# Graph message-passing layer with edge attention and hyperbolic output projection

A Trainium2 kernel in Tile, and a series of changes to it. Each change is traced through the code, then its result is given.

`window_path` handles N = 6250 nodes of F = 128 features and walks the edges in groups of `GE` = 1024, each cut into windows of `WE` = 256 and blocks of 128. For each block VectorE counts in `rank` how many earlier edges of the block share the same source id, and GpSimd then adds the edge attributes into the DRAM tables `t_src` by indirect DMA, at a row formed from rank and node so that no row repeats within one DMA. The tables are cleared from `zrow` before the edge loop, and a loop near the end reads every rank's section through `tabs`. TensorE, ScalarE and VectorE compute messages, node updates, attention and the final norms. Tile orders engines and DMAs by the recorded accesses to each tile, and `badc` gathers flags for inputs beyond the path's limits, which end in `bad`.

## The inputs

The reference program's inputs, by name, type and shape:

~~~text
x: float32 [6250, 128]
src: int32 [100000]
dst: int32 [100000]
edge_attr_128: float32 [100000, 128]
edge_attr_16: float32 [100000, 16]
edge_weight: float32 [100000]
L0_gnn_Wm1: float32 [306, 128]
L0_gnn_bm1: float32 [128]
L0_gnn_Wm2: float32 [128, 128]
L0_gnn_bm2: float32 [128]
L0_gnn_Wm3: float32 [128, 128]
L0_gnn_bm3: float32 [128]
L0_gnn_Wu1: float32 [256, 128]
L0_gnn_bu1: float32 [128]
L0_gnn_Wu2: float32 [128, 128]
L0_gnn_bu2: float32 [128]
L0_gnn_Wi1: float32 [128, 128]
L0_gnn_bi1: float32 [128]
L0_gnn_Wi2: float32 [128, 128]
L0_gnn_bi2: float32 [128]
L1_gnn_att_w: float32 [1, 384]
L1_gnn_att_b: float32 [1]
~~~

## The kernel

This version passes the check below. Parts that the changes do not touch are left out, as marked.

~~~python
from contextlib import ExitStack
import concourse.bass as bass
import concourse.tile as tile
from concourse import mybir
from concourse.masks import make_identity
from concourse._compat import with_exitstack
F32 = mybir.dt.float32
I32 = mybir.dt.int32
AF = mybir.ActivationFunctionType
OP = mybir.AluOpType
AX = mybir.AxisListType
PSUM = bass.MemoryType.PSUM
DRAM = bass.MemoryType.DRAM
P = 128
RADIAL = 50
CUTOFF = 10.0
MIN_NORM = 1e-15
CLIP = 1.0 - 1e-07
MAXNORM = 1.0 - 0.004
LN_EPS = 1e-5
BF16 = mybir.dt.bfloat16
ET = mybir.EngineType
# ... lines 23 to 48 left out
):
    nc = tc.nc
    N, F = x.shape
    E = src.shape[0]
    NB = (N + P - 1) // P
    NFULL = N // P
    NREM = N - NFULL * P
    CE = 8
    GE = P * CE
    NGF = E // GE
    TAIL = E - NGF * GE
    TP, TCE = 112, 6
    assert F == P and TAIL == TP * TCE and 0 < NREM < P
    NG = NGF + 1
    GROUPS = [(g * GE, P, CE) for g in range(NGF)] + [(NGF * GE, TP, TCE)]
    RW = 2 * F + 1
    ROWS = 50 * P
    assert ROWS >= N + P
    KR = 64
    STEP = CUTOFF / (RADIAL - 1)
    COEFF = -0.5 / STEP ** 2
    dram = ctx.enter_context(tc.tile_pool(name="dram", bufs=1, space=DRAM))
    p_src = dram.tile([NB * P, F], F32, name="p_src")
    p_dst = dram.tile([NB * P, F], F32, name="p_dst")
    t_dst = [dram.tile([ROWS, RW], F32, name=f"t_dst{i}") for i in range(2)]
    t_src = [dram.tile([ROWS, F], F32, name=f"t_src{i}") for i in range(2)]
    row_id = dram.tile([2, E], F32, name="row_id")
    row_lo = dram.tile([2, E], F32, name="row_lo")
    const = ctx.enter_context(tc.tile_pool(name="const", bufs=1))
    ident = const.tile([P, P], F32, name="ident")
    make_identity(nc, ident)
    ones = const.tile([1, 4 * P], F32, name="ones")
    nc.vector.memset(ones, 1.0)
    part = const.tile([P, 1], F32, name="part")
    nc.gpsimd.iota(part, pattern=[[0, 1]], base=0, channel_multiplier=1,
                   allow_small_or_imprecise_dtypes=True)
    dump = const.tile([P, 1], F32, name="dump")
    nc.vector.tensor_scalar(dump, part, float(N), None, op0=OP.add)
    noff = const.tile([KR, 1], F32, name="noff")
    nc.vector.tensor_scalar(noff, part[:KR], -STEP, None, op0=OP.mult)
    cols = const.tile([P, P], F32, name="cols")
    nc.gpsimd.iota(cols, pattern=[[1, P]], base=0, channel_multiplier=0,
                   allow_small_or_imprecise_dtypes=True)
    before = const.tile([P, P], F32, name="before")
    nc.vector.tensor_scalar(before, cols, part, None, op0=OP.is_lt)
    eps = const.tile([P, 1], F32, name="eps")
    nc.vector.memset(eps, LN_EPS)
    def weight(w, name):
        t = const.tile([P, F], F32, name=name)
        nc.scalar.dma_start(t, w)
        return t
    def column(b, name):
        t = const.tile([F, 1], F32, name=name)
        nc.scalar.dma_start(t, b[:, None])
        return t
    def row(b, name):
        t = const.tile([1, F], F32, name=name)
        nc.scalar.dma_start(t, b[None, :])
        return t
    wm1n = const.tile([P, 2, F], F32, name="wm1n")
    nc.scalar.dma_start(wm1n, Wm1[:2 * F].rearrange("(s k) f -> k s f", s=2))
    wm1r = const.tile([KR, F], F32, name="wm1r")
# ... lines 111 to 125 left out
    bm2r = const.tile([1, 4, F], F32, name="bm2r")
    for i in range(4):
        nc.scalar.dma_start(bm2r[:, i], bm2[None, :])
    attw = const.tile([P, 3, F], F32, name="attw")
    nc.scalar.dma_start(attw, att_w.rearrange("o (s f) -> o s f", s=3).to_broadcast([P, 3, F]))
    attb = const.tile([P, 1], F32, name="attb")
    nc.scalar.dma_start(attb, att_b[None, :].to_broadcast([P, 1]))
    keep = ctx.enter_context(tc.tile_pool(name="keep", bufs=1))
    xT = keep.tile([F, NB, P], F32, name="xT")
    idc = keep.tile([P, 2, NG, CE], I32, name="idc")
    idf = keep.tile([P, 2, NG, CE], F32, name="idf")
    lof = keep.tile([P, NG, CE], F32, name="lof")
    hif = keep.tile([P, 2, NG, CE], F32, name="hif")
    ew3 = keep.tile([P, NG, CE], F32, name="ew3")
    with tc.tile_pool(name="init", bufs=1) as init, \
            tc.tile_pool(name="initw", bufs=3) as initw, \
            tc.tile_pool(name="initp", bufs=2, space=PSUM) as initp:
# ... lines 143 to 146 left out
        x_sb = init.tile([P, NB, F], F32, name="x_sb")
# ... lines 148 to 150 left out
        RP = 80
        raw = init.tile([RP, 2, E // RP], I32, name="raw")
        for s, v in enumerate((src, dst)):
            nc.sync.dma_start(raw[:, s], v.rearrange("(p c) -> p c", p=RP))
        rawlo = init.tile([RP, 2, E // RP], I32, name="rawlo")
        nc.vector.tensor_single_scalar(rawlo, raw, P - 1, OP.bitwise_and)
        for t, r in ((raw, row_id), (rawlo, row_lo)):
            rf = init.tile([RP, 2, E // RP], F32, name="rf", bufs=2)
# ... lines 159 to 161 left out
        part_i = init.tile([P, 2, NG, CE], I32, name="part_i")
        nc.vector.tensor_single_scalar(part_i, idc, 7, OP.arith_shift_right)
        nc.vector.tensor_copy(hif, part_i)
        lo_i = init.tile([P, NG, CE], I32, name="lo_i")
        nc.vector.tensor_single_scalar(lo_i, idc[:, 0], P - 1, OP.bitwise_and)
        nc.vector.tensor_copy(lof, lo_i)
        zero = init.tile([P, 3200], F32, name="zero")
# ... lines 169 to 174 left out
        for b0 in range(0, NB, 4):
            nb = min(4, NB - b0)
            pt = initp.tile([F, 4, P], F32, name="pt")
# ... lines 178 to 180 left out
            pj = initp.tile([P, 4, 2, F], F32, name="pj")
            for i in range(nb):
                nc.tensor.matmul(pj[:, i], lhsT=xT[:, b0 + i], rhs=wm1n, start=True, stop=True)
            pj_sb = initw.tile([P, 4, 2, F], F32, name="pj_sb")
# ... lines 185 to 188 left out
    with tc.tile_pool(name="eload", bufs=2) as eload, \
            tc.tile_pool(name="egat", bufs=3) as egat, \
            tc.tile_pool(name="ework", bufs=2) as ework, \
            tc.tile_pool(name="eout", bufs=6) as eout, \
            tc.tile_pool(name="ep1", bufs=2, space=PSUM) as ep1, \
            tc.tile_pool(name="ep2", bufs=2, space=PSUM) as ep2, \
            tc.tile_pool(name="ep3", bufs=3, space=PSUM) as ep3:
        state = {}
        def fetch(g):
            e0, n, C = GROUPS[g]
            ne = n * C
            vals = egat.tile([P, CE, RW], F32, name="vals")
# ... lines 201 to 203 left out
            ids = eload.tile([P, 2, GE], F32, name="ids")
            nc.sync.dma_start(ids[:n, :, :ne], row_id[:, e0:e0 + ne].partition_broadcast(n))
            dist = eload.tile([KR, GE], F32, name="dist")
            nc.sync.dma_start(dist[:, :ne], edge_weight[e0:e0 + ne].partition_broadcast(KR))
            ga = egat.tile([P, CE, F], F32, name="ga")
            gb = egat.tile([P, CE, F], F32, name="gb")
# ... lines 210 to 214 left out
            same = ework.tile([P, 2, CE, P], F32, name="same")
# ... lines 216 to 219 left out
            earlier = ework.tile([P, 2, CE, P], F32, name="earlier", bufs=1)
            dup = ework.tile([P, 2, CE], F32, name="dup")
# ... lines 222 to 225 left out
            to = ework.tile([P, 2, CE], F32, name="to")
            nc.vector.tensor_scalar(to[:n, :, :C], col, -1.0, dump[:n], op0=OP.mult, op1=OP.add)
            nc.vector.tensor_mul(to[:n, :, :C], to[:n, :, :C], dup[:n, :, :C])
            rows = ework.tile([P, 2, CE], I32, name="rows")
            nc.vector.tensor_add(rows[:n, :, :C], to[:n, :, :C], col)
            rbf = ework.tile([KR, CE, P], F32, name="rbf")
# ... lines 232 to 235 left out
        def messages(g):
            e0, n, C = GROUPS[g]
            vals, ga, gb, same, rows, rbf = state.pop(g)
            prod = ework.tile([P, CE, F], F32, name="prod", bufs=1)
# ... lines 240 to 243 left out
            h1 = ework.tile([F, CE, P], F32, name="h1")
            for c0 in range(0, C, 4):
                cc = min(4, C - c0)
                pa = ep1.tile([F, 4, P], F32, name="pa")
# ... lines 248 to 253 left out
                pb = ep2.tile([P, 4, F], F32, name="pb")
# ... lines 255 to 260 left out
            for c in range(C):
                ps = ep3.tile([P, RW + F], F32, name="ps")
# ... lines 263 to 266 left out
                sums = eout.tile([P, RW + F], F32, name="sums")
# ... lines 268 to 282 left out
    node = ctx.enter_context(tc.tile_pool(name="node", bufs=1))
    x1 = node.tile([P, NB, F], F32, name="x1")
    sup = node.tile([P, NB, F], F32, name="sup")
    mv = node.tile([P, NB, 2], F32, name="mv")
    a_t = node.tile([P, 2, NB], F32, name="a_t")
    s_log = node.tile([P, NB], F32, name="s_log")
    stat = ctx.enter_context(tc.tile_pool(name="stat", bufs=1))
    def layernorm(t, tag):
        for b in range(NB):
            st = stat.tile([P, 6], F32, name="st", bufs=4)
            nc.vector.bn_stats(st, t[:, b])
            nc.vector.bn_aggr(mv[:, b], st)
        rstd = stat.tile([P, NB], F32, name="rstd")
        nc.scalar.activation(rstd, mv[:, :, 1], AF.Sqrt, bias=eps)
        nc.vector.reciprocal(rstd, rstd)
        for b in range(NB):
            nc.vector.tensor_scalar(t[:, b], t[:, b], mv[:, b, 0:1], rstd[:, b:b + 1],
                                    op0=OP.subtract, op1=OP.mult)
    CB = 7
    assert NB % CB == 0
    with tc.tile_pool(name="nload", bufs=2) as nload, \
            tc.tile_pool(name="nwork", bufs=2) as nwork, \
            tc.tile_pool(name="np", bufs=1, space=PSUM) as npp:
        for b0 in range(0, NB, 4):
            nb = min(4, NB - b0)
            rs = slice(b0 * P, (b0 + nb) * P)
            agg = nload.tile([P, 4, RW], F32, name="agg")
            agg2 = nload.tile([P, 4, RW], F32, name="agg2")
# ... lines 311 to 313 left out
            rc = nwork.tile([P, 4], F32, name="rc")
# ... lines 315 to 318 left out
            pt = npp.tile([F, 4, P], F32, name="pt", bufs=2)
            pc = npp.tile([1, 4, P], F32, name="pc")
# ... lines 321 to 323 left out
            aT = nwork.tile([F, 4, P], F32, name="aT")
            nc.scalar.copy(aT[:, :nb], pt[:, :nb])
            cT = nwork.tile([1, 4, P], F32, name="cT")
            nc.vector.tensor_copy(cT[:, :nb], pc[:, :nb])
            po = npp.tile([F, 4, P], F32, name="po")
            nc.tensor.matmul(po[:, :nb], lhsT=wm3, rhs=aT[:, :nb], start=True, stop=False)
            nc.tensor.matmul(po[:, :nb], lhsT=bm3r, rhs=cT[:, :nb], start=False, stop=True)
            oT = nwork.tile([F, 4, P], F32, name="oT")
            nc.vector.tensor_copy(oT[:, :nb], po[:, :nb])
            pu = npp.tile([F, 4, P], F32, name="pu")
            nc.tensor.matmul(pu[:, :nb], lhsT=wu1a, rhs=xT[:, b0:b0 + nb], start=True, stop=False)
            nc.tensor.matmul(pu[:, :nb], lhsT=wu1b, rhs=oT[:, :nb], start=False, stop=True)
            u1 = nwork.tile([F, 4, P], F32, name="u1")
            nc.scalar.activation(u1[:, :nb], pu[:, :nb], AF.Silu, bias=bu1c)
            pv = npp.tile([F, 4, P], F32, name="pv")
            nc.tensor.matmul(pv[:, :nb], lhsT=wu2, rhs=u1[:, :nb], start=True, stop=True)
            u2 = nwork.tile([F, 4, P], F32, name="u2")
            nc.vector.tensor_scalar(u2[:, :nb], pv[:, :nb], bu2c, None, op0=OP.add)
            pw = npp.tile([F, 4, P], F32, name="pw")
            nc.tensor.matmul(pw[:, :nb], lhsT=wi1, rhs=u2[:, :nb], start=True, stop=True)
            u3 = nwork.tile([F, 4, P], F32, name="u3")
            nc.scalar.activation(u3[:, :nb], pw[:, :nb], AF.Silu, bias=bi1c)
            py = npp.tile([P, 4, F], F32, name="py")
# ... lines 347 to 352 left out
        n2 = stat.tile([P, NB], F32, name="n2")
        for b0 in range(0, NB, CB):
            xb = x1[:, b0:b0 + CB]
            for other, to in ((xb, n2), (attw[:, 0:1].to_broadcast([P, CB, F]), a_t[:, 0]),
                              (attw[:, 1:2].to_broadcast([P, CB, F]), a_t[:, 1])):
                sq = nwork.tile([P, CB, F], F32, name="sq")
                nc.vector.tensor_mul(sq, xb, other)
                nc.vector.tensor_reduce(to[:, b0:b0 + CB], sq, AX.X, OP.add)
        pn = stat.tile([P, NB], F32, name="pn")
        nc.scalar.activation(pn, n2, AF.Sqrt)
        nc.vector.tensor_scalar(pn, pn, MIN_NORM, None, op0=OP.max)
        y = stat.tile([P, NB], F32, name="y")
        nc.vector.tensor_scalar(y, pn, CLIP, None, op0=OP.min)
        lp = stat.tile([P, NB], F32, name="lp")
        lm = stat.tile([P, NB], F32, name="lm")
# ... lines 368 to 371 left out
        y2 = stat.tile([P, NB], F32, name="y2")
        se = stat.tile([P, NB], F32, name="se")
# ... lines 374 to 380 left out
        near = stat.tile([P, NB], F32, name="near")
# ... lines 382 to 388 left out
    att_sum = node.tile([P, 2, NB], F32, name="att_sum")
    with tc.tile_pool(name="aload", bufs=2) as aload, \
            tc.tile_pool(name="awork", bufs=2) as awork, \
            tc.tile_pool(name="ap1", bufs=3, space=PSUM) as ap1, \
            tc.tile_pool(name="ap2", bufs=1, space=PSUM) as ap2:
        pS = ap2.tile([P, 2, NB], F32, name="pS")
        for g, (e0, n, C) in enumerate(GROUPS):
            ne = n * C
            los = aload.tile([P, 2, GE], F32, name="los")
            nc.sync.dma_start(los[:, :, :ne], row_lo[:, e0:e0 + ne].partition_broadcast(P))
            ohT = awork.tile([P, 2, CE, P], F32, name="ohT")
# ... lines 400 to 402 left out
            hot = awork.tile([P, CE, 3, NB], F32, name="hot")
# ... lines 404 to 407 left out
            lo = awork.tile([P, CE, P], F32, name="lo")
# ... lines 409 to 411 left out
            pg = ap1.tile([P, CE, 2, 64], F32, name="pg")
# ... lines 413 to 416 left out
            pick = awork.tile([P, CE, 2, NB], F32, name="pick")
            nc.vector.tensor_mul(pick[:n, :C], pg[:n, :C, :, :NB], hot[:n, :C, 0:2])
            lg = awork.tile([P, CE], F32, name="lg")
# ... lines 420 to 429 left out
    with tc.tile_pool(name="fload", bufs=3) as fload, tc.tile_pool(name="fwork", bufs=2) as fwork:
        rc = stat.tile([P, NB], F32, name="rc")
        nc.vector.tensor_scalar(rc, att_sum[:, 0], 1.0, None, op0=OP.max)
        nc.vector.reciprocal(rc, rc)
        f1 = stat.tile([P, NB], F32, name="f1")
        nc.vector.tensor_scalar(f1, att_sum[:, 1], 1.0, None, op0=OP.add)
        nc.vector.tensor_mul(f1, f1, s_log)
        n2 = stat.tile([P, NB], F32, name="n2b")
        for b0 in range(0, NB, CB):
            sl = slice(b0, b0 + CB)
            fa = fload.tile([P, CB, F], F32, name="fa")
            fb = fload.tile([P, CB, F], F32, name="fb")
# ... lines 442 to 446 left out
            xs = fwork.tile([P, CB, F], F32, name="xs")
            nc.vector.tensor_mul(xs, x1[:, sl], f1[:, sl, None].to_broadcast([P, CB, F]))
            nc.vector.tensor_add(sup[:, sl], sup[:, sl], xs)
            sq = fwork.tile([P, CB, F], F32, name="sq2")
            nc.vector.tensor_mul(sq, sup[:, sl], sup[:, sl])
            nc.vector.tensor_reduce(n2[:, sl], sq, AX.X, OP.add)
        nrm = stat.tile([P, NB], F32, name="nrm")
        nc.scalar.activation(nrm, n2, AF.Sqrt)
        un = stat.tile([P, NB], F32, name="un")
        nc.vector.tensor_scalar(un, nrm, MIN_NORM, None, op0=OP.max)
        fac = stat.tile([P, NB], F32, name="fac")
# ... lines 458 to 460 left out
        xn = stat.tile([P, NB], F32, name="xn")
# ... lines 462 to 473 left out
W = 64
WE = 256
RK = 4
NT = 2
# ... lines 478 to 503 left out
):
    nc = tc.nc
    with tc.tile_pool(name="verdict", bufs=1) as verdict:
        bad = verdict.tile([1, 1], I32, name="bad")
# ... lines 508 to 515 left out
def window_path(ctx, tc, bad, x, src, dst, edge_attr, edge_weight, Wm1, bm1, Wm2, bm2, Wm3, bm3,
                Wu1, bu1, Wu2, bu2, Wi1, bi1, Wi2, bi2, att_w, att_b, out):
    nc = tc.nc
    N, F = x.shape
    E = src.shape[0]
    NB = (N + P - 1) // P
    NFULL = N // P
    NREM = N - NFULL * P
    ROWS = 50 * P
    RROWS = ROWS + P
    KR = 64
    STEP = CUTOFF / (RADIAL - 1)
    COEFF = -0.5 / STEP ** 2
    GE = 4 * WE
    NG = (E + GE - 1) // GE
    NWIN = (E + WE - 1) // WE
    LAST = E - (NWIN - 1) * WE
    TAIL = E - (NG - 1) * GE
    assert F == P and 0 < NREM < P and LAST % 2 == 0 and LAST < WE and WE - LAST <= E
    assert N + GE - TAIL + (NG * 4 - NWIN) * 0 > 0 and N + WE - LAST <= ROWS and NG <= P
    LP = LAST // 2
    def windows(g):
        return min(4, NWIN - 4 * g)
    dram = ctx.enter_context(tc.tile_pool(name="dram", bufs=1, space=DRAM))
    p_src = dram.tile([ROWS, F], F32, name="p_src")
    p_dst = dram.tile([ROWS, F], F32, name="p_dst")
    t_src = [dram.tile([RK * RROWS, F], F32, name=f"t_src{i}") for i in range(NT)]
    x_t = dram.tile([F, NB, P], F32, name="x_t")
    row_lo = dram.tile([2, NG, GE], BF16, name="row_lo")
    const = ctx.enter_context(tc.tile_pool(name="const", bufs=1))
    ident = const.tile([P, P], F32, name="ident")
    make_identity(nc, ident)
    part = const.tile([P, 1], F32, name="part")
    nc.gpsimd.iota(part, pattern=[[0, 1]], base=0, channel_multiplier=1,
                   allow_small_or_imprecise_dtypes=True)
    dump = const.tile([P, 1], F32, name="dump")
    nc.vector.tensor_scalar(dump, part, float(RK * RROWS - P), None, op0=OP.add)
    cols = const.tile([P, P], F32, name="cols")
    nc.gpsimd.iota(cols, pattern=[[1, P]], base=0, channel_multiplier=0,
                   allow_small_or_imprecise_dtypes=True)
    pads = const.tile([1, GE - TAIL], I32, name="pads")
    nc.gpsimd.iota(pads, pattern=[[1, GE - TAIL]], base=N, channel_multiplier=0)
    negs = const.tile([1, GE - TAIL], I32, name="negs")
    nc.vector.memset(negs, -1)
    cols_b = const.tile([P, P], BF16, name="cols_b")
    nc.vector.tensor_copy(cols_b, cols)
    ones = const.tile([1, P], F32, name="ones")
    nc.vector.memset(ones, 1.0)
    ones_b = const.tile([P, P], BF16, name="ones_b")
    nc.vector.memset(ones_b, 1.0)
    before = const.tile([P, P], BF16, name="before")
    nc.vector.tensor_scalar(before, cols, part, None, op0=OP.is_lt)
    eps = const.tile([P, 1], F32, name="eps")
    nc.vector.memset(eps, LN_EPS)
    noff = const.tile([P, 1], F32, name="noff")
    nc.vector.tensor_scalar(noff, part, -float(KR), -STEP, op0=OP.add, op1=OP.mult)
    def weight(w, name):
        t = const.tile([P, F], F32, name=name)
        nc.scalar.dma_start(t, w)
        return t
    def column(b, name):
        t = const.tile([F, 1], F32, name=name)
        nc.scalar.dma_start(t, b[:, None])
        return t
    def row(b, name):
        t = const.tile([1, F], F32, name=name)
        nc.scalar.dma_start(t, b[None, :])
        return t
    wm1n = const.tile([P, 2, F], F32, name="wm1n")
    nc.scalar.dma_start(wm1n, Wm1[:2 * F].rearrange("(s k) f -> k s f", s=2))
    NL = 8
    lws = []
    for i in range(NL):
        lw = const.tile([P, F], F32, name=f"lw{i}")
# ... lines 590 to 594 left out
    bm2x = const.tile([P, F], F32, name="bm2x")
    nc.scalar.dma_start(bm2x, bm2[None, :].to_broadcast([P, F]))
    bm2p = const.tile([P, 4, F], BF16, name="bm2p")
    ones3 = const.tile([P, P], BF16, name="ones3")
    third = const.tile([P, P], F32, name="third")
    nc.vector.tensor_scalar(third, part.to_broadcast([P, P]), 3.0, None, op0=OP.is_lt)
    nc.vector.tensor_copy(ones3, third)
    def split3(pool, t, shape, tag):
        parts = []
        for i in range(3):
            b = pool.tile(shape, BF16, name=f"{tag}{i}")
            nc.vector.tensor_copy(b, t)
            if i < 2:
                nc.vector.tensor_sub(t, t, b)
            parts.append(b)
        return parts
# ... lines 611 to 621 left out
    attw = const.tile([P, 3, F], F32, name="attw")
    nc.scalar.dma_start(attw, att_w.rearrange("o (s f) -> o s f", s=3).to_broadcast([P, 3, F]))
    attb = const.tile([P, 1], F32, name="attb")
    nc.scalar.dma_start(attb, att_b[None, :].to_broadcast([P, 1]))
    keep = ctx.enter_context(tc.tile_pool(name="keep", bufs=1))
    src_i = keep.tile([P, 8, NG], I32, name="src_i")
    src_f = keep.tile([P, 8, NG], F32, name="src_f")
    row_f = keep.tile([P, 8, NG], F32, name="row_f")
    rel = keep.tile([P, 8, NG], F32, name="rel")
    hif = keep.tile([P, 2, 8, NG], F32, name="hif")
    lof = keep.tile([P, 8, NG], F32, name="lof")
    rank = keep.tile([P, 8, NG], F32, name="rank")
    ew3 = keep.tile([P, 8, NG], F32, name="ew3")
    nodeid = keep.tile([P, 4, NG], F32, name="nodeid")
    base_i = keep.tile([1, 4, NG], I32, name="base_i")
    badc = keep.tile([P, 1], F32, name="badc")
    acc = keep.tile([P, 3, ROWS], F32, name="acc")
# ... lines 639 to 641 left out
    with tc.tile_pool(name="init", bufs=1) as init, \
            tc.tile_pool(name="initw", bufs=2) as initw, \
            tc.tile_pool(name="initp", bufs=2, space=PSUM) as initp:
        for lo in range(0, NB, 7):
            hi = min(lo + 7, NB)
            x_sb = initw.tile([P, 7, F], F32, name="x_sb")
# ... lines 648 to 654 left out
            for b0 in range(lo, hi, 4):
                nb = min(4, hi - b0)
                pt = initp.tile([F, 4, P], F32, name="pt")
                for i in range(nb):
                    nc.tensor.transpose(pt[:, i], x_sb[:, b0 - lo + i], ident)
                xT = initw.tile([F, 4, P], F32, name="xT")
                nc.vector.tensor_copy(xT[:, :nb], pt[:, :nb])
                nc.scalar.dma_start(x_t[:, b0:b0 + nb], xT[:, :nb])
                pj = initp.tile([P, 4, 2, F], F32, name="pj")
                for i in range(nb):
                    nc.tensor.matmul(pj[:, i], lhsT=xT[:, i], rhs=wm1n, start=True, stop=True)
                pj_sb = initw.tile([P, 4, 2, F], F32, name="pj_sb")
# ... lines 667 to 670 left out
        zrow = init.tile([P, 10 * F], F32, name="zrow")
# ... lines 672 to 674 left out
        raw = init.tile([NG, 2, GE], I32, name="raw")
        for s, v in enumerate((src, dst)):
            nc.scalar.dma_start(raw[:NG - 1, s], v[:(NG - 1) * GE].rearrange("(g e) -> g e", e=GE))
            nc.scalar.dma_start(raw[NG - 1:, s, :TAIL], v[None, (NG - 1) * GE:])
            nc.scalar.dma_start(raw[NG - 1:, s, TAIL:], (pads, negs)[s])
        rawf = init.tile([NG, 2, GE], F32, name="rawf")
        nc.vector.tensor_copy(rawf, raw)
        dw = rawf[:, 1].rearrange("g (k e) -> g k e", e=WE)
        mx = init.tile([NG, 4], F32, name="mx")
        nc.vector.tensor_reduce(mx, dw, AX.X, OP.max)
        gone = init.tile([NG, 4, WE], F32, name="gone")
        nc.vector.tensor_scalar(gone, dw, 0.0, 1e6, op0=OP.is_lt, op1=OP.mult)
        nc.vector.tensor_add(gone, gone, dw)
        base = init.tile([NG, 4], F32, name="base")
        nc.vector.tensor_reduce(base, gone, AX.X, OP.min)
        nc.vector.tensor_sub(mx, mx, base)
        nc.vector.tensor_scalar(base, base, 0.0, float(ROWS - W), op0=OP.max, op1=OP.min)
        wide = init.tile([NG, 1], F32, name="wide")
        nc.vector.tensor_reduce(wide, mx, AX.X, OP.max)
        nc.vector.tensor_scalar(badc[:NG], wide, float(W), None, op0=OP.is_ge)
        pbase = initp.tile([P, 4, P], F32, name="pt")
        basex = init.tile([NG, 4, P], F32, name="basex")
# ... lines 697 to 700 left out
        nc.vector.tensor_copy(base_i, pbase[:1, :, :NG])
        nc.vector.tensor_scalar(nodeid, pbase[:, :, :NG], part, None, op0=OP.add)
        baseb = init.tile([P, 4, NG], F32, name="baseb")
        nc.vector.tensor_copy(baseb, pbase[:, :, :NG])
        dst_i = init.tile([P, 8, NG], I32, name="dst_i")
        for s, t in enumerate((src_i, dst_i)):
            for h in range(2):
                pi = initp.tile([P, 4, P], F32, name="pt")
                for j in range(4):
                    k, c = divmod(4 * h + j, 2)
                    nc.tensor.transpose(
                        pi[:, j, :NG],
                        rawf[:, s].rearrange("g (k p c) -> g k c p", k=4, c=2)[:, k, c],
                        ident[:NG, :NG])
                nc.vector.tensor_copy(t[:, 4 * h:4 * h + 4], pi[:, :, :NG])
# ... lines 716 to 721 left out
        ti = init.tile([P, 8, NG], I32, name="ti")
# ... lines 723 to 726 left out
        nc.vector.tensor_copy(lof, ti)
        nc.vector.tensor_scalar(row_f, lof, float(ROWS // P), None, op0=OP.mult)
        nc.vector.tensor_add(row_f, row_f, hif[:, 0])
        nc.vector.tensor_single_scalar(raw, raw, P - 1, OP.bitwise_and)
        for s in range(2):
            rb = init.tile([NG, 4, 2, P], BF16, name="rb", bufs=2)
            nc.vector.tensor_copy(rb, raw[:, s].rearrange("g (k p c) -> g k c p", k=4, c=2))
            nc.scalar.dma_start(row_lo[s], rb.rearrange("g k c p -> g (k c p)"))
        b3 = split3(init, bm2x, [P, F], "bm2s")
        pick3 = init.tile([P, F], F32, name="pick3")
        sum3 = init.tile([P, F], F32, name="sum3")
        for i in range(3):
            is_i = init.tile([P, 1], F32, name=f"is{i}")
            nc.vector.tensor_scalar(is_i, part, float(i), None, op0=OP.is_equal)
            nc.vector.tensor_scalar(pick3 if i else sum3, b3[i], is_i, None, op0=OP.mult)
            if i:
                nc.vector.tensor_add(sum3, sum3, pick3)
        nc.vector.tensor_copy(bm2p, sum3[:, None].to_broadcast([P, 4, F]))
        nc.vector.memset(acc, 0.0)
        for t in t_src:
            for r in range(RK):
                for i in range(5):
                    nc.sync.dma_start(
                        t[r * RROWS:r * RROWS + ROWS].rearrange("(p i r) f -> i p (r f)", p=P, i=5)[i],
                        zrow)
    with tc.tile_pool(name="eload", bufs=2) as eload, \
            tc.tile_pool(name="eattr", bufs=3) as eattr, \
            tc.tile_pool(name="egat", bufs=4) as egat, \
            tc.tile_pool(name="ework", bufs=2) as ework, \
            tc.tile_pool(name="ep1", bufs=2, space=PSUM) as ep1, \
            tc.tile_pool(name="ep2", bufs=2, space=PSUM) as ep2, \
            tc.tile_pool(name="ep3", bufs=2, space=PSUM) as ep3:
        state = {}
        n_scatter = 0
        def fetch(g):
            nk = windows(g)
            e0 = g * GE
            ne = min(GE, E - e0)
            whole = ne == nk * WE
            ga = state.pop(("ga", g))
            attr = eattr.tile([P, 4, 2, F], F32, name="attr")
            rows = eload.tile([P, GE], I32, name="rows_all")
            near = eload.tile([P, GE], F32, name="near")
            near_i = near.bitcast(I32)
            nf = nk if whole else nk - 1
            if not whole:
                nc.vector.memset(attr[:, nk - 1], 0.0)
                nc.vector.memset(rows, -1)
                nc.vector.memset(near_i[:KR], -1)
                nc.vector.memset(near[KR:], 0.0)
                nc.sync.dma_start(attr[:LP, nk - 1],
                                  edge_attr[e0 + nf * WE:e0 + ne].rearrange("(p c) f -> p c f", c=2))
            nc.sync.dma_start(attr[:, :nf], edge_attr[e0:e0 + nf * WE].rearrange(
                "(k p c) f -> p k c f", k=nf, c=2))
            nc.sync.dma_start(rows[:, :ne], src[e0:e0 + ne].partition_broadcast(P))
            nc.sync.dma_start(near_i[:KR, :ne], dst[e0:e0 + ne].partition_broadcast(KR))
            nc.sync.dma_start(near[KR:, :ne], edge_weight[e0:e0 + ne].partition_broadcast(KR))
            for k in range(nk):
                at = nc.values_load(base_i[0:1, k, g:g + 1], engines=(ET.SP,), min_val=0,
                                    max_val=ROWS - W, skip_runtime_bounds_check_because="clamped")
                nc.sync.dma_start(lws[(4 * g + k) % NL][:W], p_dst[bass.ds(at, W)])
            seen = ework.tile([P, P], BF16, name="seen", bufs=1)
            by_block = rows.rearrange("p (k j c) -> p k c j", k=4, c=2)
            for b in range(2 * nk):
                nc.vector.scalar_tensor_tensor(
                    seen, by_block[:, b // 2, b % 2], src_f[:, b, g:g + 1], before,
                    op0=OP.is_equal, op1=OP.mult, accum_out=rank[:, b, g:g + 1])
            to = ework.tile([P, 8], F32, name="to")
            nc.vector.scalar_tensor_tensor(to[:, :2 * nk], rank[:, :2 * nk, g], float(RROWS),
                                           row_f[:, :2 * nk, g], op0=OP.mult, op1=OP.add)
            to_i = ework.tile([P, 8], I32, name="to_i")
            nc.vector.tensor_scalar(to_i[:, :2 * nk], to[:, :2 * nk], dump, None, op0=OP.min)
            feat = ework.tile([P, 4, 2, P], F32, name="feat")
            nb_ = near.rearrange("p (k j c) -> p k c j", k=4, c=2)
            ni_ = near_i.rearrange("p (k j c) -> p k c j", k=4, c=2)
            nc.scalar.activation(feat[KR:, :nk], nb_[KR:, :nk], AF.Square, bias=noff[KR:])
            nc.scalar.activation(feat[KR:, :nk], feat[KR:, :nk], AF.Exp, scale=COEFF)
            for k in range(nk):
                nc.vector.tensor_scalar(feat[:KR, k], ni_[:KR, k], nodeid[:KR, k, g:g + 1], None,
                                        op0=OP.is_equal)
            hot = ework.tile([P, 8, W], F32, name="hot")
            nc.vector.tensor_tensor(
                hot[:, :2 * nk], cols[:, None, :W].to_broadcast([P, 2 * nk, W]),
                rel[:, :2 * nk, g, None].to_broadcast([P, 2 * nk, W]), op=OP.is_equal)
            hot_b = ework.tile([P, 8, W], BF16, name="hot_b")
            nc.scalar.copy(hot_b[:, :2 * nk], hot[:, :2 * nk])
            state[g] = ga, attr, to_i, feat, hot, hot_b
        def move(g, ahead):
            nonlocal n_scatter
            if ahead < NG:
                ga = egat.tile([P, 8, F], F32, name="ga")
                state["ga", ahead] = ga
            for b in range(8):
# ... lines 820 to 823 left out
                if 0 <= g and b < 2 * windows(g):
                    attr, to_i = state[g][1:3]
                    t = t_src[n_scatter % NT]
                    n_scatter += 1
                    nc.gpsimd.indirect_dma_start(
                        out=t[:, :], out_offset=bass.IndirectOffsetOnAxis(ap=to_i[:, b:b + 1], axis=0),
                        in_=attr[:, b // 2, b % 2], in_offset=None, compute_op=OP.add)
        def messages(g):
# ... lines 832 to 834 left out
            prod = ework.tile([P, 8, F], F32, name="prod", bufs=1)
# ... lines 836 to 838 left out
            for k0 in range(0, nk, 2):
                kk = min(2, nk - k0)
                nb = 2 * kk
                pa = ep1.tile([F, 4, P], F32, name="pa")
# ... lines 843 to 848 left out
                h1 = ework.tile([F, 4, P], F32, name="h1")
                nc.scalar.activation(h1[:, :nb], pa[:, :nb], AF.Silu, bias=bm1c)
                pb = ep2.tile([P, 4, F], F32, name="pb")
# ... lines 852 to 854 left out
                h2 = ework.tile([P, 4, F], F32, name="h2")
                nc.scalar.activation(h2[:, :nb], pb[:, :nb], AF.Silu)
                ps = ep3.tile([P, 2, 3, W], F32, name="ps")
# ... lines 858 to 881 left out
    node = ctx.enter_context(tc.tile_pool(name="node", bufs=1))
    x1 = node.tile([P, NB, F], F32, name="x1")
    sup = acc[:, 1].rearrange("p (b f) -> p b f", f=F)
    mv = node.tile([P, NB, 2], F32, name="mv")
    a_t = node.tile([P, 2, NB], F32, name="a_t")
    s_log = node.tile([P, NB], F32, name="s_log")
    stat = ctx.enter_context(tc.tile_pool(name="stat", bufs=1))
    def layernorm(t, tag):
        for b in range(NB):
            st = stat.tile([P, 6], F32, name="st", bufs=4)
            nc.vector.bn_stats(st, t[:, b])
            nc.vector.bn_aggr(mv[:, b], st)
        rstd = stat.tile([P, NB], F32, name="rstd")
        nc.scalar.activation(rstd, mv[:, :, 1], AF.Sqrt, bias=eps)
        nc.vector.reciprocal(rstd, rstd)
        for b in range(NB):
            nc.vector.tensor_scalar(t[:, b], t[:, b], mv[:, b, 0:1], rstd[:, b:b + 1],
                                    op0=OP.subtract, op1=OP.mult)
    CB = 7
    assert NB % CB == 0
    with tc.tile_pool(name="nwork", bufs=2) as nwork, \
            tc.tile_pool(name="np", bufs=1, space=PSUM) as npp:
        for b0 in range(0, NB, 4):
            nb = min(4, NB - b0)
            sl = slice(b0 * P, (b0 + nb) * P)
            xT = nwork.tile([F, 4, P], F32, name="xT")
            nc.sync.dma_start(xT[:, :nb], x_t[:, b0:b0 + nb])
            pm = npp.tile([P, 4, P], F32, name="pm")
            pn_ = npp.tile([P, 4], F32, name="pn")
# ... lines 911 to 915 left out
            rc = nwork.tile([P, 4], F32, name="rc")
# ... lines 917 to 920 left out
            po = npp.tile([F, 4, P], F32, name="po")
            nc.tensor.matmul(po[:, :nb], lhsT=wm3, rhs=acc[:, 0, sl], start=True, stop=False)
            nc.tensor.matmul(po[:, :nb], lhsT=bm3r, rhs=acc[:1, 2, sl], start=False, stop=True)
            oT = nwork.tile([F, 4, P], F32, name="oT")
            nc.vector.tensor_copy(oT[:, :nb], po[:, :nb])
            pu = npp.tile([F, 4, P], F32, name="pu")
            nc.tensor.matmul(pu[:, :nb], lhsT=wu1a, rhs=xT[:, :nb], start=True, stop=False)
            nc.tensor.matmul(pu[:, :nb], lhsT=wu1b, rhs=oT[:, :nb], start=False, stop=True)
            u1 = nwork.tile([F, 4, P], F32, name="u1")
            nc.scalar.activation(u1[:, :nb], pu[:, :nb], AF.Silu, bias=bu1c)
            pv = npp.tile([F, 4, P], F32, name="pv")
            nc.tensor.matmul(pv[:, :nb], lhsT=wu2, rhs=u1[:, :nb], start=True, stop=True)
            u2 = nwork.tile([F, 4, P], F32, name="u2")
            nc.vector.tensor_scalar(u2[:, :nb], pv[:, :nb], bu2c, None, op0=OP.add)
            pw = npp.tile([F, 4, P], F32, name="pw")
            nc.tensor.matmul(pw[:, :nb], lhsT=wi1, rhs=u2[:, :nb], start=True, stop=True)
            u3 = nwork.tile([F, 4, P], F32, name="u3")
            nc.scalar.activation(u3[:, :nb], pw[:, :nb], AF.Silu, bias=bi1c)
            py = npp.tile([P, 4, F], F32, name="py")
# ... lines 940 to 945 left out
        n2 = stat.tile([P, NB], F32, name="n2")
        for b0 in range(0, NB, CB):
            xb = x1[:, b0:b0 + CB]
            for other, to in ((xb, n2), (attw[:, 0:1].to_broadcast([P, CB, F]), a_t[:, 0]),
                              (attw[:, 1:2].to_broadcast([P, CB, F]), a_t[:, 1])):
                sq = nwork.tile([P, CB, F], F32, name="sq")
                nc.vector.tensor_mul(sq, xb, other)
                nc.vector.tensor_reduce(to[:, b0:b0 + CB], sq, AX.X, OP.add)
        pn = stat.tile([P, NB], F32, name="pn")
        nc.scalar.activation(pn, n2, AF.Sqrt)
        nc.vector.tensor_scalar(pn, pn, MIN_NORM, None, op0=OP.max)
        y = stat.tile([P, NB], F32, name="y")
        nc.vector.tensor_scalar(y, pn, CLIP, None, op0=OP.min)
        lp = stat.tile([P, NB], F32, name="lp")
        lm = stat.tile([P, NB], F32, name="lm")
# ... lines 961 to 964 left out
        y2 = stat.tile([P, NB], F32, name="y2")
        se = stat.tile([P, NB], F32, name="se")
# ... lines 967 to 973 left out
        near = stat.tile([P, NB], F32, name="near")
# ... lines 975 to 982 left out
    att_sum = node.tile([P, 2, NB], F32, name="att_sum")
    with tc.tile_pool(name="aload", bufs=2) as aload, \
            tc.tile_pool(name="awork", bufs=2) as awork, \
            tc.tile_pool(name="ap1", bufs=4, space=PSUM) as ap1, \
            tc.tile_pool(name="ap2", bufs=1, space=PSUM) as ap2:
        pS = ap2.tile([P, 4, NB], F32, name="pS")
        for g in range(NG):
            n = 2 * windows(g)
            los = aload.tile([P, 2, 8, P], BF16, name="los")
            for s in range(2):
                nc.sync.dma_start(los[:, s], row_lo[s, g].partition_broadcast(P))
            ohT = awork.tile([P, 2, 8, P], BF16, name="ohT")
            nc.vector.tensor_scalar(ohT, los, part, None, op0=OP.is_equal)
            hi = awork.tile([P, 8, 2, NB], BF16, name="hi")
            at = awork.tile([P, 8, 4, NB], BF16, name="at")
# ... lines 998 to 1002 left out
            lo = awork.tile([P, 8, P], BF16, name="lo")
            for b in range(n):
                nc.vector.tensor_scalar(lo[:, b], cols_b, lof[:, b, g:g + 1], None, op0=OP.is_equal)
            lg = awork.tile([P, 8], F32, name="lg")
            for b0 in range(0, n, 4):
                nb = min(4, n - b0)
                pg = ap1.tile([P, 4, 2, NB], F32, name="pg")
# ... lines 1010 to 1014 left out
                pick = awork.tile([P, 4, 2, NB], F32, name="pick")
                nc.vector.tensor_mul(pick[:, :nb], pg[:, :nb], hi[:, b0:b0 + nb])
                nc.vector.tensor_reduce(lg[:, b0:b0 + nb],
                                        pick[:, :nb].rearrange("p b s h -> p b (s h)"), AX.X, OP.add)
            nc.vector.tensor_add(lg[:, :n], lg[:, :n], ew3[:, :n, g])
            nc.scalar.activation(lg[:, :n], lg[:, :n], AF.Sigmoid, bias=attb)
# ... lines 1021 to 1030 left out
    with tc.tile_pool(name="fload", bufs=3) as fload, tc.tile_pool(name="fwork", bufs=2) as fwork, \
            tc.tile_pool(name="fp", bufs=1, space=PSUM) as fp:
        rmax = stat.tile([P, 1], F32, name="rmax")
        nc.vector.tensor_reduce(rmax, rank.rearrange("p b g -> p (b g)"), AX.X, OP.max)
        nc.vector.tensor_scalar(rmax, rmax, float(RK), None, op0=OP.is_ge)
        nc.vector.tensor_tensor(badc, badc, rmax, op=OP.max)
        pq = fp.tile([1, P], F32, name="pq")
        nc.tensor.matmul(pq, lhsT=badc, rhs=ident, start=True, stop=True)
        nc.vector.tensor_reduce(bad, pq, AX.X, OP.max)
        rc = stat.tile([P, NB], F32, name="rc")
        nc.vector.tensor_scalar(rc, att_sum[:, 0], 1.0, None, op0=OP.max)
        nc.vector.reciprocal(rc, rc)
        f1 = stat.tile([P, NB], F32, name="f1")
        nc.vector.tensor_scalar(f1, att_sum[:, 1], 1.0, None, op0=OP.add)
        nc.vector.tensor_mul(f1, f1, s_log)
        n2 = stat.tile([P, NB], F32, name="n2b")
        tabs = [t[r * RROWS:r * RROWS + ROWS].rearrange("(p r) f -> p r f", p=P)
                for t in t_src for r in range(RK)]
        for b0 in range(0, NB, CB):
            sl = slice(b0, b0 + CB)
            fa = fload.tile([P, CB, F], F32, name="fa")
            nc.sync.dma_start(fa, tabs[0][:, sl])
            for t in tabs[1:]:
                fb = fload.tile([P, CB, F], F32, name="fb")
# ... lines 1055 to 1058 left out
            xs = fwork.tile([P, CB, F], F32, name="xs")
            nc.vector.tensor_mul(xs, x1[:, sl], f1[:, sl, None].to_broadcast([P, CB, F]))
            nc.vector.tensor_add(sup[:, sl], sup[:, sl], xs)
            sq = fwork.tile([P, CB, F], F32, name="sq2")
            nc.vector.tensor_mul(sq, sup[:, sl], sup[:, sl])
            nc.vector.tensor_reduce(n2[:, sl], sq, AX.X, OP.add)
        nrm = stat.tile([P, NB], F32, name="nrm")
        nc.scalar.activation(nrm, n2, AF.Sqrt)
        un = stat.tile([P, NB], F32, name="un")
        nc.vector.tensor_scalar(un, nrm, MIN_NORM, None, op0=OP.max)
        fac = stat.tile([P, NB], F32, name="fac")
# ... lines 1070 to 1072 left out
        xn = stat.tile([P, NB], F32, name="xn")
        nc.vector.tensor_mul(xn, fac, nrm)
        nc.vector.tensor_scalar(xn, xn, MAXNORM, None, op0=OP.max)
        nc.vector.reciprocal(xn, xn)
        nc.vector.tensor_scalar(xn, xn, MAXNORM, None, op0=OP.mult)
        nc.vector.tensor_mul(fac, fac, xn)
        for b0 in range(0, NB, CB):
# ... lines 1080 to 1085 left out
_INS = ['x', 'src', 'dst', 'edge_attr_128', 'edge_weight',
# ... lines 1087 to 1089 left out
_OUTS = [((6250, 128), 'float32')]
def kernel(**inputs):
# ... lines 1092 to 1098 left out
    for name in _INS:
        a = _np.ascontiguousarray(inputs[name])
        arrays[f"in_{name}_dram"] = a
        args.append(nc.dram_tensor(f"in_{name}_dram", a.shape, _mybir.dt.from_np(a.dtype), kind="ExternalInput").ap())
    for i, (shape, dtype) in enumerate(_OUTS):
        dt = _mybir.dt.from_np(_np.dtype(dtype))
        args.append(nc.dram_tensor(f"out_{i}_dram", shape, dt, kind="ExternalOutput").ap())
# ... lines 1106 to 1111 left out
~~~

## The check

Each version is built for the chip and then run in the instruction-level simulator with its race detector on. The run must end, and the outputs must be finite and agree with the reference within bounds. A version can fail by a data race (a PSUM bank conflict among them), a semaphore race, a deadlock, NaN or inf, wrong values, a read of memory that it has not written, or a refusal by the build. The simulator fills memory that was never written with NaN and refuses most reads of bytes that still belong to an earlier tile. Tile gives a tile its slot at its first write; tiles of one tag take their slots in the order in which the code first writes them, while other ready work may be reordered; a deadlock over slots is found when the kernel is built.

## Change 1, to the kernel above

~~~diff
--- before.py
+++ after.py
@@ -539,7 +539,7 @@
     dram = ctx.enter_context(tc.tile_pool(name="dram", bufs=1, space=DRAM))
     p_src = dram.tile([ROWS, F], F32, name="p_src")
     p_dst = dram.tile([ROWS, F], F32, name="p_dst")
-    t_src = [dram.tile([RK * RROWS, F], F32, name=f"t_src{i}") for i in range(NT)]
+    t_src = [dram.tile([RK * ROWS, F], F32, name=f"t_src{i}") for i in range(NT)]
     x_t = dram.tile([F, NB, P], F32, name="x_t")
     row_lo = dram.tile([2, NG, GE], BF16, name="row_lo")
     const = ctx.enter_context(tc.tile_pool(name="const", bufs=1))
@@ -548,8 +548,6 @@
     part = const.tile([P, 1], F32, name="part")
     nc.gpsimd.iota(part, pattern=[[0, 1]], base=0, channel_multiplier=1,
                    allow_small_or_imprecise_dtypes=True)
-    dump = const.tile([P, 1], F32, name="dump")
-    nc.vector.tensor_scalar(dump, part, float(RK * RROWS - P), None, op0=OP.add)
     cols = const.tile([P, P], F32, name="cols")
     nc.gpsimd.iota(cols, pattern=[[1, P]], base=0, channel_multiplier=0,
                    allow_small_or_imprecise_dtypes=True)
@@ -747,7 +745,7 @@
             for r in range(RK):
                 for i in range(5):
                     nc.sync.dma_start(
-                        t[r * RROWS:r * RROWS + ROWS].rearrange("(p i r) f -> i p (r f)", p=P, i=5)[i],
+                        t[r * ROWS:(r + 1) * ROWS].rearrange("(p i r) f -> i p (r f)", p=P, i=5)[i],
                         zrow)
     with tc.tile_pool(name="eload", bufs=2) as eload, \
             tc.tile_pool(name="eattr", bufs=3) as eattr, \
@@ -792,10 +790,10 @@
                     seen, by_block[:, b // 2, b % 2], src_f[:, b, g:g + 1], before,
                     op0=OP.is_equal, op1=OP.mult, accum_out=rank[:, b, g:g + 1])
             to = ework.tile([P, 8], F32, name="to")
-            nc.vector.scalar_tensor_tensor(to[:, :2 * nk], rank[:, :2 * nk, g], float(RROWS),
-                                           row_f[:, :2 * nk, g], op0=OP.mult, op1=OP.add)
+            nc.vector.tensor_scalar(to[:, :2 * nk], rank[:, :2 * nk, g], float(RK - 1), float(ROWS),
+                                    op0=OP.min, op1=OP.mult)
             to_i = ework.tile([P, 8], I32, name="to_i")
-            nc.vector.tensor_scalar(to_i[:, :2 * nk], to[:, :2 * nk], dump, None, op0=OP.min)
+            nc.vector.tensor_add(to_i[:, :2 * nk], to[:, :2 * nk], row_f[:, :2 * nk, g])
             feat = ework.tile([P, 4, 2, P], F32, name="feat")
             nb_ = near.rearrange("p (k j c) -> p k c j", k=4, c=2)
             ni_ = near_i.rearrange("p (k j c) -> p k c j", k=4, c=2)
@@ -1044,7 +1042,7 @@
         nc.vector.tensor_scalar(f1, att_sum[:, 1], 1.0, None, op0=OP.add)
         nc.vector.tensor_mul(f1, f1, s_log)
         n2 = stat.tile([P, NB], F32, name="n2b")
-        tabs = [t[r * RROWS:r * RROWS + ROWS].rearrange("(p r) f -> p r f", p=P)
+        tabs = [t[r * ROWS:(r + 1) * ROWS].rearrange("(p r) f -> p r f", p=P)
                 for t in t_src for r in range(RK)]
         for b0 in range(0, NB, CB):
             sl = slice(b0, b0 + CB)
~~~

The change gives each rank in `t_src` exactly `ROWS` rows, removes `dump`, and clamps the rank at `RK - 1` when forming `to_i`. Two things are to be checked: whether zeroing, `to_i` and `tabs` agree on where every rank's rows lie within `t_src`, and whether any result in which `rank` reaches `RK`, so that clamped rows can coincide, is rejected through `badc`.

`ROWS` is 50 * 128 = 6400, so each table has `RK * ROWS` = 25600 rows. For r from 0 to 3 the clearing loop takes `t[r * ROWS:(r + 1) * ROWS]`, and its five `zrow` transfers of 128 times 10 rows cover all 6400. `to` is min(rank, 3) * 6400, and `to_i` adds `row_f`, which is `lof` * 50 plus `hif[:, 0]`. The assert `N + WE - LAST <= ROWS` keeps the padded ids of the windows walked under 6400, so the largest index is 19200 + 6399 = 25599, the last row, exact in float32. `tabs` cuts at the same multiples of 6400 and puts row lo * 50 + hi at partition lo, position hi. The three agree.

The clamp goes into `to`; `rank` keeps its full count. Within a block `before` selects earlier edges, so equal ids get distinct ranks, and two rows can coincide only when some rank is at least 4. `rmax` takes the maximum of the unclamped `rank`, `is_ge` with `float(RK)` flags it in `badc`, and the product with `ident` carries it through `pq` into `bad`. Every coincidence is flagged.

Verdict: it passes the check.

Result: the version passed the check.

## Change 2, on top of change 1

This one passes the check and is taken as given; a later change starts from it.

~~~diff
--- before.py
+++ after.py
@@ -522,7 +522,6 @@
     NFULL = N // P
     NREM = N - NFULL * P
     ROWS = 50 * P
-    RROWS = ROWS + P
     KR = 64
     STEP = CUTOFF / (RADIAL - 1)
     COEFF = -0.5 / STEP ** 2
~~~

## Change 3, on top of change 2

~~~diff
--- before.py
+++ after.py
@@ -674,9 +674,8 @@
             nc.scalar.dma_start(raw[:NG - 1, s], v[:(NG - 1) * GE].rearrange("(g e) -> g e", e=GE))
             nc.scalar.dma_start(raw[NG - 1:, s, :TAIL], v[None, (NG - 1) * GE:])
             nc.scalar.dma_start(raw[NG - 1:, s, TAIL:], (pads, negs)[s])
-        rawf = init.tile([NG, 2, GE], F32, name="rawf")
-        nc.vector.tensor_copy(rawf, raw)
-        dw = rawf[:, 1].rearrange("g (k e) -> g k e", e=WE)
+        dw = init.tile([NG, 4, WE], F32, name="dw")
+        nc.vector.tensor_copy(dw, raw[:, 1].rearrange("g (k e) -> g k e", e=WE))
         mx = init.tile([NG, 4], F32, name="mx")
         nc.vector.tensor_reduce(mx, dw, AX.X, OP.max)
         gone = init.tile([NG, 4, WE], F32, name="gone")
@@ -699,6 +698,8 @@
         nc.vector.tensor_scalar(nodeid, pbase[:, :, :NG], part, None, op0=OP.add)
         baseb = init.tile([P, 4, NG], F32, name="baseb")
         nc.vector.tensor_copy(baseb, pbase[:, :, :NG])
+        rawf = init.tile([NG, 2, GE], F32, name="rawf")
+        nc.vector.tensor_copy(rawf, raw)
         dst_i = init.tile([P, 8, NG], I32, name="dst_i")
         for s, t in enumerate((src_i, dst_i)):
             for h in range(2):
~~~

The change converts the `dst` half of `raw` into a new tile `dw` for the window bounds, and moves the full conversion into `rawf` to just before the transposes. Two things are to be checked: whether `rawf` still receives the ids in `raw` before the in-place `bitwise_and` alters them, and whether the `init` pool fits in SBUF with `dw` added beside `rawf`.

`raw` holds the integer ids for both halves. `dw` is converted straight from `raw[:, 1]`, giving the same 4 by 256 floats per group that the view of `rawf` gave, and `mx` and `gone` read them there. `rawf` is filled by `nc.vector.tensor_copy(rawf, raw)` before the loop over `(src_i, dst_i)`, whose transposes read it. The in-place `nc.vector.tensor_single_scalar(raw, raw, P - 1, OP.bitwise_and)` comes after that loop, and Tile holds this write behind the earlier reads of `raw`. `rawf` therefore receives whole ids.

`dw` adds 4 KiB per partition. With `NG <= P`, the printed `init` tiles are `raw` 8, `rawf` 8, `zrow` 5, `dw` 4, `gone` 4, `rb` 4, `basex` 2, at most 10 for `dst_i`, `ti` and `baseb`, and under 2 for the rest: 47 KiB. `initw` takes 2 * 9.5 = 19, making 66. The edge pools open over the same `const` and `keep` once these close, and their printed tiles take 70: `eload` 16, `eattr` 12, `egat` 16, `ework` 26. By the printed tiles, the addition stays below a peak the kernel already accommodates.

Verdict: it passes the check.

Result: the version passed the check.

## Change 4, to the kernel above

~~~diff
--- before.py
+++ after.py
@@ -747,7 +747,7 @@
             for r in range(RK):
                 for i in range(5):
                     nc.sync.dma_start(
-                        t[r * RROWS:r * RROWS + ROWS].rearrange("(p i r) f -> i p (r f)", p=P, i=5)[i],
+                        t[r * ROWS:(r + 1) * ROWS].rearrange("(p i r) f -> i p (r f)", p=P, i=5)[i],
                         zrow)
     with tc.tile_pool(name="eload", bufs=2) as eload, \
             tc.tile_pool(name="eattr", bufs=3) as eattr, \
~~~

The change makes the `zrow` transfers clear `t_src` at a stride of `ROWS` rows per rank, leaving the allocation, scatter and `tabs` as they were. Two things are to be checked: whether every row that is read through `tabs` has been zeroed, and whether every row that the scatter in `move` adds into, and that is later read, held zero beforehand.

With `ROWS` = 6400 the four ranks' `zrow` transfers now cover rows 0 to 25599 without a gap. `tabs` still steps by `RROWS` = 6528, so the rank 3 section runs from 19584 to 25983. Its last 384 rows, from 25600, are never cleared. With 50 rows per partition, partition 121 starts at 19584 + 6050 = 25634, so partitions 121 to 127 lie wholly in the uncleared part. At `b0` = 0 the slice takes rows 0 to 6 of each of these seven partitions. Ranks 0 to 2 end at row 19455 and are clean, so the first pass over `t_src[0]` meets never-written rows at rank 3, and the simulator holds them as NaN.

The scatter adds at rank * 6528 + `row_f`. For ranks 0 to 2 every such row was zero. For rank 3, an index of 25600 or more names a row with no zero in it, and `compute_op=OP.add` onto NaN leaves NaN, so no edge can make those rows valid. The `dump` rows from 25984 are outside every `tabs` slice. NaN is read through `tabs` whatever the edges are.

Verdict: it produces NaN or inf.

Result: the version produced NaN or inf.

~~~text
NonfiniteError: t_src0_63 has 6272 nan elements, 5.46875%
~~~
